# A change to a kernel

A Trainium2 kernel in raw Bass. Each change is traced through the code before it is run; then its result is given, and at the end why.

## The inputs

From the reference program:

~~~python
kernel_name = 'mk_seq_preln_d1_jaxref_r8_90b794'
~~~

The reference program's inputs, by name, type and shape:

~~~text
L0_attn_x: float32 [4, 1024, 128]
L0_attn_wq: float32 [128, 128]
L0_attn_w_down: float32 [128, 64]
L0_attn_wk_up: float32 [64, 128]
L0_attn_wv_up: float32 [64, 128]
L0_attn_wo: float32 [128, 128]
L0_ffn_gate_w: float32 [8, 128]
L0_ffn_gate_k: float32 [8, 128, 512]
L0_ffn_up_k: float32 [8, 128, 512]
L0_ffn_down_k: float32 [8, 512, 128]
L0_ffn_sh_gate: float32 [128, 256]
L0_ffn_sh_up: float32 [128, 256]
L0_ffn_sh_down: float32 [256, 128]
~~~

## The kernel

This version passes the check below. Parts that the changes do not touch are left out, as marked.

~~~python
from contextlib import ExitStack
import numpy as np
import concourse.bass as bass
from concourse import mybir
# ... lines 5 to 10 stand in the diff
P = 128
B, T, E = 4, 1024, 128
# ... lines 13 to 15 left out
NG = B * GB
L = 64
PAGE = 32
NPAGE = T // PAGE
W = 512
TC = W // P
NCH = B * T // W
# ... lines 23 to 28 stand in the diff
Q_SLOTS = ((0, 3), (1, 3), (2, 2))
SLOT_ROWS = 8 * D
# ... lines 31 to 33 left out
ROUNDS = [(c, kt) for c in range(T // W) for kt in range(TC * (c + 1))]
# ... lines 35 to 49 left out
def max_units():
    n, out = 0, []
    for slot in MAX_SLOTS:
        here = []
        for ck, qt in slot:
# ... lines 55 to 59 left out
    return out
MAX_UNITS = max_units()
# ... lines 62 to 70 stand in the diff
            return ctx.enter_context(nc.sbuf_tensor(name, shape, dt))
        def sem(name):
            return ctx.enter_context(nc.semaphore(name))
        ident = sb("ident", [P, P])
        x_all = sb("x_all", [P, NT, E])
        v_all = sb("v_all", [P, NG, TB, HG * (D + 1)])
        attn = sb("attn", [P, NG + 1, TB, HG * D])
        wg_sb = sb("wg_sb", [P, NE, F])
        wu_sb = sb("wu_sb", [P, NE, F])
        wd_sb = sb("wd_sb", [P, NE, F // P, E])
        sg_sb = sb("sg_sb", [P, FS])
        su_sb = sb("su_sb", [P, FS])
        sd_sb = sb("sd_sb", [P, FS // P, E])
# ... lines 84 to 90 stand in the diff
            if start is not None:
                at[0] = start
            v = arena[:, at[0]:at[0] + words]
            at[0] += words
            assert at[0] <= arena.shape[1]
            if dt is not F32:
                v = v.bitcast(dt)
            if len(shape) == 2:
                v = v.rearrange("p (a b) -> p a b", a=shape[0])
            elif len(shape) == 3:
                v = v.rearrange("p (a b c) -> p a b c", a=shape[0], b=shape[1])
            return v
        cos_sb = view(T, (T,), start=0)
        sin_sb = view(T, (T,))
# ... lines 105 to 118 left out
        wv_sb = view(E, (E,))
        wdn_sb = view(L, (L,))
        QK_WORDS = HG * T // 2
        q_op = [view(QK_WORDS, (HG, T), BF16, start=0 if i == 0 else None) for i in range(3)]
        k_op = [view(QK_WORDS, (HG, T), BF16) for i in range(3)]
        prob = view(3 * HG * W, (3, HG, W))
        a_tok = view(2 * W, (2, W), start=0)
# ... lines 126 to 134 stand in the diff
        mx = sb("mx", [P, 3, HG, TC])
        mx1 = sb("mx1", [P, HG, TC])
# ... lines 137 to 139 left out
        st = sb("st", [P, NT, 6])
        mean = sb("mean", [P, NT])
# ... lines 142 to 150 stand in the diff
        top_va = sb("top_va", [P, NT, NE])
# ... lines 152 to 159 stand in the diff
        s_ew = sem("expert_weights_loaded")
        s_vone = sem("v_ones_set")
        s_pc = [sem(f"page_rows_loaded{i}") for i in range(3)]
        s_st = sem("stats_done")
        s_d1 = sem("dve_step")
        s_a1 = sem("act_step")
        s_wp = sem("weights_permuted")
# ... lines 167 to 199 left out
        s_z = sem("zeroed")
        s_at = sem("attn_staged")
        s_atp = sem("attn_turned")
        s_att = sem("attn_t_ready")
# ... lines 204 to 239 stand in the diff
            sp.dma_start(wu_sb[:], up_k.rearrange("e d f -> d e f")).then_inc(s_ew, 16)
            for e in range(NE):
                sp.dma_start(wd_sb[:, e], down_k[e].rearrange("(c p) d -> p c d", p=P)).then_inc(s_ew, 16)
# ... lines 243 to 248 stand in the diff
                    sp.wait_ge(s_p2[z], n + 1)
                    for g in range(GB):
                        sp.dma_start(scr[b * GB + g, :, :, half * W:half * W + W].rearrange("a r t -> r a t"),
                                     parts[32 * g:32 * g + 32, z]).then_inc(s_sc[z], 16)
            for z in range(2):
                sp.sem_inc(s_sc[z], 1)
            with sp.Fori(0, B) as b:
                for half in range(2):
                    store_parts(b, half)
            for z in range(2):
                sp.wait_ge(s_sc[z], 16 * GB * NCH + 1)
            for i in range(3):
                for dst, src in ((q_op[i], page_q), (k_op[i], page_k)):
                    n = src.shape[0]
                    sp.dma_start(dst[MASK_ROW:MASK_ROW + n],
                                 src.bitcast(BF16).unsqueeze(1).to_broadcast([n, HG, T])).then_inc(s_pc[i], 16)
            def load(i, buf):
                row = 0
                for part, n in Q_SLOTS:
                    src = q_scr[i, part].rearrange("(d j) t -> d (j t)", d=D).unsqueeze(0)
                    sp.dma_start(q_op[buf][row:row + n * D].rearrange("r j t -> r (j t)"),
                                 src.to_broadcast([n, D, HG * T])).then_inc(s_ld[buf], 16)
                    row += n * D
                src = k_scr[i].rearrange("a (d j) t -> (a d) (j t)", d=D)
                sp.dma_start(k_op[buf][0:6 * D].rearrange("r j t -> r (j t)"),
                             src.unsqueeze(0).to_broadcast([2, 3 * D, HG * T])).then_inc(s_ld[buf], 16)
                sp.dma_start(k_op[buf][6 * D:8 * D].rearrange("r j t -> r (j t)"),
                             src[0:2 * D]).then_inc(s_ld[buf], 16)
            def max_rows(i, buf, c):
                sp.wait_ge(s_ms, (i * 2 + c + 1) * 4)
                sp.dma_start(m_scr[i, c].rearrange("a (r n) -> r a n", n=P), m_part[:, c]).then_inc(s_mw[c], 16)
                sp.wait_ge(s_mw[c], (i + 1) * 16)
# ... lines 281 to 286 left out
            def group(i, k, more):
                max_rows(i + 1, (k + 1) % 3, 0)
                max_rows(i + 1, (k + 1) % 3, 1)
                if more:
                    sp.wait_ge(s_s2, (i + 1) * NU)
                    load(i + 3, k)
            with sp.Fori(0, 4) as p:
                for k in range(3):
# ... lines 295 to 303 stand in the diff
            def own_wait(s, value):
# ... lines 305 to 310 stand in the diff
                    pool.wait_ge(s_rm[z], n + 1)
                    pool.wait_ge(s_r1[z], n + 1)
                    pool.tensor_tensor(roped[:, z], rope_a[:, z], rope_b[:, z], ALU.add).then_inc(s_rs[z], 1)
                for z in range(2):
                    pool.wait_ge(s_p1[z], n + 1)
                    pool.tensor_tensor(parts[:, z, 2], rest[:, z], parts[:, z, 1],
                                       ALU.subtract).then_inc(s_p2[z], 1)
# ... lines 318 to 322 left out
            def split(i, c):
                k = (i * 2 + c) * 4
                own_wait(s_mn, i * 2 + c + 1)
                pool.tensor_copy(m_part[:, c, 0], m_neg[:, c]).then_inc(s_ms, 1)
                pool.wait_ge(s_ms, k + 1)
                pool.tensor_tensor(m_rest[:, c], m_neg[:, c], m_part[:, c, 0], ALU.subtract).then_inc(s_ms, 1)
                own_wait(s_ms, k + 2)
                pool.tensor_copy(m_part[:, c, 1], m_rest[:, c]).then_inc(s_ms, 1)
                pool.wait_ge(s_ms, k + 3)
                pool.tensor_tensor(m_part[:, c, 2], m_rest[:, c], m_part[:, c, 1],
                                   ALU.subtract).then_inc(s_ms, 1)
            pool.wait_ge(s_vr, NCH)
# ... lines 335 to 337 left out
            def group(i, k):
                own_wait(s_pv, i * NR + 3)
                values(i + 1, (k + 1) % 3)
                for c in range(2):
                    own_wait(s_mw[c], (i + 1) * 16)
                    split(i + 1, c)
            with pool.Fori(0, (NG - 1) // 3) as p:
# ... lines 345 to 365 stand in the diff
            act.activation(rstd[:], var[:], ACT.Sqrt).then_inc(s_a1, 1)
            def turn(b, half):
                n = b * 2 + half
                act.wait_ge(s_xtp, n + 1)
                act.activation(xn_t[:, half], ps[0][:], ACT.Copy).then_inc(s_xt, 1)
            def project(b, half, last):
                n = b * 2 + half
                act.wait_ge(s_lp, n + 1)
                act.activation(lat_t[0:L, half], ps[3][0:L], ACT.Copy).then_inc(s_lt, 1)
# ... lines 375 to 382 left out
                for z in range(2):
                    act.wait_ge(s_rs[z], n + 1)
                    act.wait_ge(s_sc[z], n * 16 * GB + 1)
                    act.activation(parts[:, z, 0], roped[:, z], ACT.Copy).then_inc(s_p0[z], 1)
                for z in range(2):
                    act.wait_ge(s_r1[z], n + 2)
                    act.activation(parts[:, z, 1], rest[:, z], ACT.Copy).then_inc(s_p1[z], 1)
# ... lines 390 to 396 left out
            def exps(i, k, r):
                c, kt = ROUNDS[r]
                w = W - low(c, kt)
                for u, heads in enumerate(UNITS[r]):
# ... lines 401 to 404 left out
                    act.activation(prob[:, r % 3, heads[0]:heads[0] + len(heads), 0:w],
                                   ps[(NU * k + n) % 3][:, 0:len(heads) * w].rearrange("p (j t) -> p j t", t=w),
                                   ACT.Exp, scale=SCALE).then_inc(s_ex, 1)
# ... lines 408 to 414 stand in the diff
                    if r + 1 < NR:
                        exps(i, k, r + 1)
                    elif not last:
# ... lines 418 to 422 left out
            with act.Fori(0, (NG - 1) // 3) as p:
# ... lines 424 to 426 left out
            outputs(NG - 1, 1)
            def project_out(b, half):
# ... lines 429 to 450 stand in the diff
            def chain(ins):
                step[0] += 1
                ins.then_inc(s_d1, 1)
                dve.wait_ge(s_d1, step[0])
            def own_wait(s, value):
                dve.wait_ge(s, value)
                dve.sem_inc(s_pass[0], 1)
            for c in range(2):
                dve.memset(ps[5 + c][:], 1.0).then_inc(s_z, 1)
            dve.sem_inc(s_r1[0], 1)
# ... lines 461 to 483 stand in the diff
                a = swap.rearrange("e (g i s j) -> e s g i j", g=GB, i=D // 2, s=2)
                b_ = full.rearrange("e (g j i s) -> e s g i j", g=GB, i=D // 2, s=2)
# ... lines 486 to 492 stand in the diff
                    k = n * TC + t
                    ins = dve.tensor_scalar(xn[:, half, t * P:t * P + P], x_all[:, k],
                                            mean[:, bass.ds(k, 1)], rstd[:, bass.ds(k, 1)],
                                            ALU.subtract, ALU.mult)
                ins.then_inc(s_xn, 1)
            def project(b, half, last):
# ... lines 499 to 501 left out
                for z, (s_pj, bank) in enumerate(((s_qp, 1), (s_kp, 4))):
                    dve.wait_ge(s_pj, n + 1)
                    dve.tensor_tensor(rope_a[:, z], ps[bank][:], cos_sb[:, half * W:half * W + W], ALU.mult)
                    dve.tensor_tensor(rope_b[:, z], ps[bank + 1][:], sin_sb[:, half * W:half * W + W],
                                      ALU.mult).then_inc(s_rm[z], 1)
                for z in range(2):
                    dve.wait_ge(s_p0[z], n + 1)
                    dve.tensor_tensor(rest[:, z], roped[:, z], parts[:, z, 0], ALU.subtract).then_inc(s_r1[z], 1)
# ... lines 510 to 515 left out
            def reduce(i, slot):
                for n, ck, qt, heads in MAX_UNITS[slot]:
                    w = max_width(ck, qt)
                    dve.wait_ge(s_s1, i * NU + n + 1)
                    dve.tensor_reduce(mx[:, 0 if qt < TC else 1 + ck, heads[0]:heads[0] + len(heads), qt % TC],
                                      ps[3 + n % 2][:, 0:len(heads) * w].rearrange("p (j t) -> p j t", t=w),
                                      AX.X, ALU.max).then_inc(s_rd, 1)
# ... lines 523 to 525 left out
            def negate(i, c, event):
                dve.wait_ge(s_mi, event + 1)
                dve.tensor_scalar(m_neg[:, c], ps[7][0:HG * TC, 0:P], -1.0, None, ALU.mult).then_inc(s_mn, 1)
            def finish(i, c, place, event):
                dve.wait_ge(s_mi, event + 1)
                o = ps[7][:].rearrange("p (a e) -> p a e", e=32)
                dve.reciprocal(o_rec[:], o[:, :, D]).then_inc(s_or, 1)
                dve.wait_ge(s_or, i * 2 + (1 if c == 1 else 2))
                dve.tensor_tensor(attn[:, place, c * TC:c * TC + TC].rearrange("p t (j d) -> p (t j) d", j=HG),
                                  o[:, :, 0:D], o_rec[:].unsqueeze(2).to_broadcast([P, TC * HG, D]),
                                  ALU.mult).then_inc(s_on, 1)
# ... lines 537 to 564 left out
            dve.tensor_copy(gw_t[:], ps[3][:, 0:NE]).then_inc(s_gc, 1)
            def project_out(b, half):
                n = b * 2 + half
                k = n * TC
                dve.wait_ge(s_y, n + 1)
                dve.tensor_tensor(x_all[:, bass.ds(k, TC)], ps[1][:].rearrange("p (t e) -> p t e", e=E),
# ... lines 571 to 591 stand in the diff
                for t in range(TC):
                    ins = dve.max(top_v[:, t], logit[:, t])
                ins.then_inc(s_mxv, 1)
                own_wait(s_mxv, n + 1)
                for t in range(TC):
                    ins = dve.max_index(top_i[:, t], top_v[:, t], logit[:, t])
                ins.then_inc(s_mxi, 1)
# ... lines 599 to 648 stand in the diff
                for t in range(TC):
                    ins = pe.transpose(ps[0][:, t * P:t * P + P], xn[:, half, t * P:t * P + P], ident[:])
                ins.then_inc(s_xtp, 1)
            def project(b, half, last):
# ... lines 653 to 656 left out
                pe.matmul(ps[2][:], wq_s, xn_t[:, half], start=True, stop=True).then_inc(s_qp, 1)
                pe.matmul(ps[3][0:L], wdn_sb, xn_t[:, half], start=True, stop=True).then_inc(s_lp, 1)
                if not last:
                    turn(b + (half + 1) // 2, (half + 1) % 2)
                pe.wait_ge(s_lt, n + 1)
                pe.wait_ge(s_r1[1], n + 1)
                pe.matmul(ps[4][:], wk_p[0:L], lat_t[0:L, half], start=True, stop=True)
                pe.matmul(ps[5][:], wk_s[0:L], lat_t[0:L, half], start=True, stop=True).then_inc(s_kp, 1)
                for t in range(TC):
# ... lines 666 to 672 stand in the diff
                    project(b, half, False)
            for half in range(2):
                project(B - 1, half, half == 1)
            def max_score(i, k, n, ck, qt, heads):
                w = max_width(ck, qt)
                if not (isinstance(i, int) and i == 0 and n < 2):
# ... lines 679 to 705 left out
            def turn_max(i, c):
# ... lines 707 to 712 left out
                pe.transpose(ps[7][0:HG * TC, 0:P], src, ident[:]).then_inc(s_mi, 1)
# ... lines 714 to 717 left out
            pe.wait_ge(s_r1[0], NCH + 1)
            pe.wait_ge(s_r1[1], NCH + 1)
            pe.wait_ge(s_vr, NCH)
            pe.wait_ge(s_pc[0], 32)
            pe.wait_ge(s_ld[0], 16 * N_LD)
            for slot in range(NR):
                for n, ck, qt, heads in MAX_UNITS[slot]:
                    max_score(0, 0, n, ck, qt, heads)
            turn_max(0, 0)
# ... lines 727 to 733 stand in the diff
            def group(i, k, last):
                nk = (k + 1) % 3
                lap = 16 * N_LD
                for r in range(NR):
                    if r == 0 and not last:
                        pe.wait_ge(s_pc[nk], 32)
                        pe.wait_ge(s_ld[nk], pe_lap(i, k) * lap)
# ... lines 741 to 779 left out
            pe.transpose(ps[3][:, 0:NE], gw_row[:], ident[0:NE, 0:NE]).then_inc(s_gt, 1)
            pe.wait_ge(s_gc, 1)
            pe.sem_inc(s_atp, 2)
            def project_out(b, half):
                n = b * 2 + half
                pe.wait_ge(s_at, n + 1)
                for t in range(TC):
                    ins = pe.transpose(ps[0][:, t * P:t * P + P], a_tok[:, half, t * P:t * P + P], ident[:])
                ins.then_inc(s_atp, 1)
                pe.wait_ge(s_att, n + 1)
                pe.wait_ge(s_x1, n + 1)
                for t in range(TC):
# ... lines 792 to 802 stand in the diff
                                    start=True, stop=True)
# ... lines 804 to 838 stand in the diff
def shape_tables():
    inv = 1.0 / 10000.0 ** (np.arange(0, D, 2, dtype=np.float32) / D)
    ang = np.outer(np.arange(T, dtype=np.float32), inv)
    cos, sin = np.cos(ang).astype(np.float32), np.sin(ang).astype(np.float32)
    d = (np.arange(P) // HG) % D
    cos_t = cos[:, d // 2].T
    sin_t = sin[:, d // 2].T * np.where(d % 2 == 0, -1.0, 1.0).astype(np.float32)[:, None]
    page = np.arange(T) // PAGE
    rows = np.arange(NPAGE)[:, None]
    page_k = np.concatenate([page[None, :] == rows, np.ones((3, T))])
    page_q = np.where(page[None, :] < rows, NEG, 0.0)
    return {
        "cos_t": np.ascontiguousarray(cos_t, np.float32),
        "sin_t": np.ascontiguousarray(sin_t, np.float32),
# ... lines 853 to 859 stand in the diff
    from concourse.bass_utils import run_bass_kernel_spmd as _run
    nc = _bacc.Bacc("TRN2", target_bir_lowering=False, num_devices=1)
    arrays, args = {}, []
    given = [(n, np.ascontiguousarray(inputs[n])) for n in _INS] + list(shape_tables().items())
    for name, a in given:
        arrays[f"in_{name}_dram"] = a
        args.append(nc.dram_tensor(f"in_{name}_dram", a.shape, mybir.dt.from_np(a.dtype), kind="ExternalInput").ap())
# ... lines 867 to 870 left out
~~~

## The check

Each version is built for the chip and then run in the instruction-level simulator with its race detector on. The run must end, and the outputs must be finite and agree with the reference within bounds. A version can fail by a data race, a semaphore race, a deadlock, NaN or inf, wrong values, a read of memory that it has not written, or a refusal by the build. The simulator fills memory that was never written with NaN and refuses most reads of bytes that still belong to an earlier tile.

## Change 1, to the kernel above

~~~diff
--- before.py
+++ after.py
@@ -5,6 +5,7 @@
 F32 = mybir.dt.float32
 BF16 = mybir.dt.bfloat16
 U32 = mybir.dt.uint32
+I32 = mybir.dt.int32
 ALU = mybir.AluOpType
 ACT = mybir.ActivationFunctionType
 AX = mybir.AxisListType
@@ -23,6 +24,10 @@
 NT = B * T // P
 TB = T // P
 NE, F, FS = 8, 512, 256
+TOP = 2
+NBLK = TOP * B * T // P + NE - 1
+PLACES = NBLK * P
+MAXB = B * T // P
 EPS = 1e-5
 SCALE = 1.0 / float(np.sqrt(D))
 NEG = -1.0e30
@@ -62,9 +67,11 @@
 MAX_BEFORE = [sum(len(s) for s in MAX_UNITS[:i]) for i in range(NR + 1)]
 OT1_SLOT, OT0_SLOT, MT0_SLOT, MT1_SLOT = 1, 5, 6, 11
 def build(nc, x, wq, w_down, wk_up, wv_up, wo, gate_w, gate_k, up_k, down_k, sh_gate, sh_up, sh_down,
-          cos_t, sin_t, page_k, page_q, eye, iota8, out):
+          cos_t, sin_t, page_k, page_q, eye, before, count_t, out):
     q_scr = nc.dram_tensor("q_scr", (NG, 3, D * HG, T), BF16).ap()
     k_scr = nc.dram_tensor("k_scr", (NG, 3, D * HG, T), BF16).ap()
+    x_scr = nc.dram_tensor("x_scr", (PLACES, E), F32).ap()
+    y_scr = nc.dram_tensor("y_scr", (PLACES, E), F32).ap()
     m_scr = nc.dram_tensor("m_scr", (NG, 2, 3, HG * W), BF16).ap()
     with ExitStack() as ctx:
         def sb(name, shape, dt=F32):
@@ -84,7 +91,10 @@
         wo_sb = sb("wo_sb", [P, E])
         gw_row = sb("gw_row", [NE, E])
         gw_t = sb("gw_t", [P, NE])
-        iota_sb = sb("iota_sb", [P, NE])
+        before_sb = sb("before_sb", [P, P])
+        ones_sb = sb("ones_sb", [P, P])
+        zero_sb = sb("zero_sb", [P, E])
+        count_sb = sb("count_sb", [P, NBLK + MAXB])
         arena = sb("arena", [P, 3 * 2 * HG * T // 2 + 3 * HG * W // 1])
         at = [0]
         def view(words, shape, dt=F32, start=None):
@@ -126,9 +136,18 @@
         a_t = view(2 * W, (2, W))
         xn2 = view(2 * W, (2, W))
         xn2_c = view(2 * W, (2, W))
+        shared_at = at[0]
+        xn2_all = view(NT * E, (NT, E))
         xn2_t = view(NCH * W, (NCH, W))
         silu = view(2 * W, (2, W))
         act_t = view(2 * W, (2, W))
+        xb = view(2 * E, (2, E))
+        xb_t = view(2 * P, (2, P))
+        b_silu = view(2 * F, (2, F))
+        b_act = view(2 * F, (2, F))
+        b_act_t = view(2 * F, (2, F))
+        yb = view(2 * E, (2, E))
+        y_got = view(TOP * NT * E, (TOP, NT, E), start=shared_at)
         v_buf = sb("v_buf", [P, 3, TB, HG * (D + 1)])
         o_sb = sb("o_sb", [P, 2, W])
         o_rec = sb("o_rec", [P, TC * HG])
@@ -142,9 +161,6 @@
         var = sb("var", [P, NT])
         dif = sb("dif", [P, NT])
         rstd = sb("rstd", [P, NT])
-        mv = sb("mv", [P, TC, 2])
-        sd4 = sb("sd4", [P, TC])
-        rstd4 = sb("rstd4", [P, TC])
         logit = sb("logit", [P, TC, NE])
         top_v = sb("top_v", [P, TC, NE])
         top_i = sb("top_i", [P, TC, NE], U32)
@@ -152,8 +168,20 @@
         top_ia = sb("top_ia", [P, NT, 2])
         e_sum = sb("e_sum", [P, NT])
         top_w = sb("top_w", [P, NT, 2])
-        pick = sb("pick", [P, NT, NE])
-        comb = sb("comb", [P, NT, NE])
+        pick = [sb(f"pick{i}", [P, NT, NE]) for i in range(TOP)]
+        picked = sb("picked", [P, NT, NE])
+        total = sb("total", [P, NT, NE])
+        upto = [sb(f"upto{i}", [P, NT, NE]) for i in range(2)]
+        over_k = sb("over_k", [P, NE, MAXB])
+        blocks = sb("blocks", [P, NE])
+        b_end = [sb(f"b_end{i}", [P, NE]) for i in range(2)]
+        b_base = sb("b_base", [P, NE])
+        place = sb("place", [P, NT, NE])
+        place_f = [sb(f"place_f{i}", [P, NT]) for i in range(TOP)]
+        place_u = [sb(f"place_u{i}", [P, NT], U32) for i in range(TOP)]
+        b_past = sb("b_past", [1, NBLK, NE])
+        b_exp_f = sb("b_exp_f", [1, NBLK])
+        b_exp = sb("b_exp", [1, NBLK], I32)
         ps = [ctx.enter_context(nc.psum_tensor(f"ps{i}", [P, W], F32)) for i in range(8)]
         s_x = sem("x_loaded")
         s_w = sem("weights_loaded")
@@ -204,36 +232,57 @@
         s_y = sem("attn_projected")
         s_x1 = sem("residual_added")
         s_st2 = sem("stats2")
-        s_mv = sem("variance2")
-        s_sq = sem("deviation2")
-        s_rc = sem("rstd2")
         s_xn2 = sem("xn2_ready")
         s_xp2 = sem("xn2_turned")
         s_xc2 = sem("xn2_t_ready")
+        s_xk2 = sem("xn2_t_kept")
+        s_xk = sem("xn2_kept")
         s_lg = sem("logits")
         s_lc = sem("logits_copied")
         s_mxv = sem("top_values")
         s_mxi = sem("top_indices")
         s_tk = sem("top_kept")
-        s_cx = sem("xn2_t_kept")
         s_gt = sem("gate_w_turned")
         s_gc = sem("gate_w_t_ready")
-        s_h = sem("hidden")
-        s_si = sem("silu_ready")
-        s_ac = sem("act_ready")
-        s_dn = sem("down_added")
-        s_eo = sem("expert_added")
+        s_pk = sem("picked_ready")
+        s_cn = sem("picked_counted")
+        s_pl = sem("places_ready")
+        s_be = sem("block_experts_ready")
+        s_h = sem("shared_hidden")
+        s_si = sem("shared_silu")
+        s_ac = sem("shared_act")
+        s_dn = sem("shared_down")
+        s_sa = sem("shared_added")
+        s_xz = sem("x_scr_cleared")
+        s_xs = sem("tokens_scattered")
+        s_bl = [sem(f"block_loaded{i}") for i in range(2)]
+        s_bx = sem("block_turned")
+        s_bt = sem("block_t_ready")
+        s_bg = sem("block_gate")
+        s_bu = sem("block_up")
+        s_bs = sem("block_silu")
+        s_ba = sem("block_act")
+        s_bp = sem("block_act_turned")
+        s_bc = sem("block_act_t_ready")
+        s_bd = sem("block_down")
+        s_by = sem("block_out_copied")
+        s_bo = [sem(f"block_stored{i}") for i in range(2)]
+        s_yg = [sem(f"outputs_gathered{n}") for n in range(NCH)]
+        s_c1 = sem("first_expert_added")
+        s_c2 = sem("second_expert_added")
         s_out = sem("out_stored")
         block = ctx.enter_context(nc.Block())
         x_v = x.rearrange("b (n p) e -> p (b n) e", p=P)
         out_v = out.rearrange("b (n p) e -> p (b n) e", p=P)
+        NSH = FS // P
         N_LD = 5
         @block.sync
         def _(sp):
             sp.dma_start(x_all[:, 0:NT // 2], x_v[:, 0:NT // 2]).then_inc(s_x, 16)
             sp.dma_start(x_all[:, NT // 2:NT], x_v[:, NT // 2:NT]).then_inc(s_x, 16)
             small = [(ident[:], eye), (wq_sb, wq), (wk_sb[0:L], wk_up), (wv_sb[0:L], wv_up), (wdn_sb, w_down),
-                     (cos_sb, cos_t), (sin_sb, sin_t), (wo_sb[:], wo), (gw_row[:], gate_w), (iota_sb[:], iota8)]
+                     (cos_sb, cos_t), (sin_sb, sin_t), (wo_sb[:], wo), (gw_row[:], gate_w), (before_sb[:], before),
+                     (count_sb[:], count_t)]
             for dst, src in small:
                 sp.dma_start(dst, src).then_inc(s_w, 16)
             sp.dma_start(wg_sb[:], gate_k.rearrange("e d f -> d e f")).then_inc(s_ew, 16)
@@ -243,6 +292,9 @@
             sp.dma_start(sg_sb[:], sh_gate).then_inc(s_ew, 16)
             sp.dma_start(su_sb[:], sh_up).then_inc(s_ew, 16)
             sp.dma_start(sd_sb[:], sh_down.rearrange("(c p) d -> p c d", p=P)).then_inc(s_ew, 16)
+            sp.wait_ge(s_z, 4)
+            sp.dma_start(x_scr.rearrange("(m p) e -> p m e", p=P),
+                         zero_sb[:].unsqueeze(1).to_broadcast([P, NBLK, E])).then_inc(s_xz, 16)
             def store_parts(b, half):
                 n = b * 2 + half
                 for z, scr in enumerate((q_scr, k_scr)):
@@ -295,9 +347,28 @@
                     group(p * 3 + k, k, True)
             for i in range(12, NG - 1):
                 group(i, i % 3, i + 3 < NG)
-            with sp.Fori(0, NCH) as n:
-                sp.wait_ge(s_eo, (n + 1) * (NE + 1) + 3)
-                sp.dma_start(out_v[:, bass.ds(n * TC, TC)], x_all[:, bass.ds(n * TC, TC)]).then_inc(s_out, 16)
+            def block_in(m, par):
+                sp.dma_start(xb[:, par], x_scr[bass.ds(m * P, P), :]).then_inc(s_bl[par], 16)
+            def block_out(m, par):
+                sp.wait_ge(s_by, m + 2)
+                sp.dma_start(y_scr[bass.ds(m * P, P), :], yb[:, par]).then_inc(s_bo[par], 16)
+            sp.wait_ge(s_xs, 16 * TOP * NT)
+            for par in range(2):
+                sp.sem_inc(s_bo[par], 1)
+                block_in(par, par)
+            def slot(m, par):
+                sp.wait_ge(s_bx, m + 1)
+                block_in(m + 2, par)
+                block_out(m, par)
+            slot(0, 0)
+            with sp.Fori(0, (NBLK - 3) // 2) as p:
+                for par in (1, 0):
+                    slot(p * 2 + (1 if par else 2), par)
+            for m in range(NBLK - 2, NBLK):
+                block_out(m, m % 2)
+            for n in range(NCH):
+                sp.wait_ge(s_c2, TC * (n + 1))
+                sp.dma_start(out_v[:, n * TC:n * TC + TC], x_all[:, n * TC:n * TC + TC]).then_inc(s_out, 16)
             sp.wait_ge(s_out, 16 * NCH)
         @block.gpsimd
         def _(pool):
@@ -305,6 +376,8 @@
                 pool.wait_ge(s, value)
                 pool.sem_inc(s_pass[1], 1)
             pool.memset(v_all[:], 1.0).then_inc(s_vone, 1)
+            pool.memset(ones_sb[:], 1.0).then_inc(s_z, 1)
+            pool.memset(zero_sb[:], 0.0).then_inc(s_z, 1)
             def project(b, half):
                 n = b * 2 + half
                 for z in range(2):
@@ -345,21 +418,34 @@
                 for k in range(3):
                     group(p * 3 + k, k)
             pool.wait_ge(s_on, 2 * NG + 1)
-            pool.sem_inc(s_cx, 1)
             def stage(b, half):
                 n = b * 2 + half
                 own_wait(s_atp, n + 1)
                 pool.tensor_copy(a_tok[:, half].rearrange("p (t g e) -> p t g e", t=TC, g=GB),
                                  attn[:, bass.ds(b * GB + 1, GB), half * TC:half * TC + TC]
                                  .rearrange("p g t e -> p t g e")).then_inc(s_at, 1)
-            def keep(b, half):
-                n = b * 2 + half
-                own_wait(s_xc2, n + 1)
-                pool.tensor_copy(xn2_t[:, n], xn2_c[:, half]).then_inc(s_cx, 1)
             with pool.Fori(0, B) as b:
                 for half in range(2):
                     stage(b, half)
-                    keep(b, half)
+            with pool.Fori(0, B) as b:
+                for half in range(2):
+                    own_wait(s_xn2, b * 2 + half + 1)
+                    pool.tensor_copy(xn2_all[:, bass.ds((b * 2 + half) * TC, TC)],
+                                     xn2[:, half].rearrange("p (t e) -> p t e", e=E)).then_inc(s_xk, 1)
+            pool.wait_ge(s_xk, NCH)
+            pool.wait_ge(s_pl, 2)
+            pool.wait_ge(s_xz, 16)
+            for t in range(NT):
+                for i in range(TOP):
+                    pool.indirect_dma_start(x_scr, bass.IndirectOffsetOnAxis(ap=place_u[i][:, t:t + 1], axis=0),
+                                            xn2_all[:, t], None, bounds_check=PLACES - 1).then_inc(s_xs, 16)
+            for par in range(2):
+                pool.wait_ge(s_bo[par], 16 * ((NBLK + 1 - par) // 2) + 1)
+            for t in range(NT):
+                for i in range(TOP):
+                    pool.indirect_dma_start(y_got[:, i, t], None, y_scr,
+                                            bass.IndirectOffsetOnAxis(ap=place_u[i][:, t:t + 1], axis=0),
+                                            bounds_check=PLACES - 1).then_inc(s_yg[t // TC], 16)
         @block.scalar
         def _(act):
             act.wait_ge(s_d1, 6)
@@ -408,7 +494,7 @@
             def outputs(i, c):
                 act.wait_ge(s_pv, i * NR + (TC if c == 0 else NR) + 3)
                 act.activation(o_sb[:, c], ps[5 + c][:], ACT.Copy).then_inc(s_ob[c], 1)
-            act.wait_ge(s_z, 2)
+            act.wait_ge(s_z, 4)
             exps(0, 0, 0)
             def group(i, k, last):
                 for r in range(NR):
@@ -429,22 +515,54 @@
                 n = b * 2 + half
                 act.wait_ge(s_atp, n + 3)
                 act.activation(a_t[:, half], ps[0][:], ACT.Copy).then_inc(s_att, 1)
-                act.wait_ge(s_mv, n + 1)
-                act.activation(sd4[:], mv[:, :, 1], ACT.Sqrt).then_inc(s_sq, 1)
+            with act.Fori(0, B) as b:
+                for half in range(2):
+                    project_out(b, half)
+            act.wait_ge(s_d1, 14)
+            act.activation(rstd[:], var[:], ACT.Sqrt).then_inc(s_a1, 1)
+            def keep(b, half):
+                n = b * 2 + half
                 act.wait_ge(s_xp2, n + 1)
-                act.wait_ge(s_cx, n + 1)
                 act.activation(xn2_c[:, half], ps[2][:], ACT.Copy).then_inc(s_xc2, 1)
+                act.activation(xn2_t[:, n], ps[2][:], ACT.Copy).then_inc(s_xk2, 1)
             with act.Fori(0, B) as b:
                 for half in range(2):
-                    project_out(b, half)
-            act.wait_ge(s_d1, 8)
+                    keep(b, half)
+            act.wait_ge(s_d1, 17)
             act.activation(top_va[:], top_va[:], ACT.Exp).then_inc(s_a1, 1)
-            NS = NE * (F // P) + FS // P
             with act.Fori(0, NCH) as n:
-                for s in range(NS):
-                    act.wait_ge(s_h, n * NS + s + 1)
-                    act.wait_ge(s_ac, n * NS + s + 1)
+                for s in range(NSH):
+                    act.wait_ge(s_h, n * NSH + s + 1)
+                    act.wait_ge(s_ac, n * NSH + s + 1)
                     act.activation(silu[:, s % 2], ps[s % 2][:], ACT.Silu).then_inc(s_si, 1)
+            def block_t(m, par):
+                act.wait_ge(s_bx, m + 1)
+                act.activation(xb_t[:, par], ps[0][:, 0:P], ACT.Copy).then_inc(s_bt, 1)
+            def block_silu(m, par):
+                act.wait_ge(s_bg, m + 1)
+                if not (isinstance(m, int) and m < 2):
+                    act.wait_ge(s_ba, m - 1)
+                act.activation(b_silu[:, par], ps[1 + par][:], ACT.Silu).then_inc(s_bs, 1)
+            def block_y(m, par, lap):
+                act.wait_ge(s_bd, m + 1)
+                act.wait_ge(s_bo[par], lap * 16 + 1)
+                act.activation(yb[:, par], ps[7][:, 0:E], ACT.Copy).then_inc(s_by, 1)
+            def slot(m, par, lap):
+                block_silu(m, par)
+                if not (isinstance(m, int) and m < 2):
+                    block_y(m - 2, par, lap - 1)
+                if not (isinstance(m, int) and m + 1 >= NBLK):
+                    block_t(m + 1, 1 - par)
+            act.sem_inc(s_by, 1)
+            block_t(0, 0)
+            for m in range(2):
+                slot(m, m, 0)
+            with act.Fori(1, NBLK // 2) as p:
+                for par in range(2):
+                    slot(p * 2 + par, par, p)
+            slot(NBLK - 1, 0, NBLK // 2)
+            block_y(NBLK - 2, 1, (NBLK - 2) // 2)
+            block_y(NBLK - 1, 0, (NBLK - 1) // 2)
         @block.vector
         def _(dve):
             step = [0]
@@ -461,23 +579,25 @@
             dve.sem_inc(s_r1[1], 1)
             dve.sem_inc(s_on, 1)
             dve.sem_inc(s_ac, 2)
-            dve.sem_inc(s_eo, 3)
+            dve.sem_inc(s_sa, 1)
             dve.sem_inc(s_x1, 1)
             dve.sem_inc(s_lc, 1)
             dve.wait_ge(s_x, 32)
             with dve.Fori(0, NT) as t:
                 dve.bn_stats(st[:, t], x_all[:, t]).then_inc(s_st, 1)
             dve.wait_ge(s_st, NT)
-            chain(dve.tensor_tensor(mean[:], st[:, :, 1], st[:, :, 4], ALU.add))
-            chain(dve.tensor_tensor(dif[:], st[:, :, 1], st[:, :, 4], ALU.subtract))
-            chain(dve.tensor_tensor(var[:], st[:, :, 2], st[:, :, 5], ALU.add))
-            chain(dve.tensor_tensor(dif[:], dif[:], dif[:], ALU.mult))
-            chain(dve.tensor_scalar(var[:], var[:], 1.0 / E, EPS, ALU.mult, ALU.add))
-            chain(dve.scalar_tensor_tensor(var[:], dif[:], 0.25, var[:], ALU.mult, ALU.add))
-            dve.wait_ge(s_a1, 1)
-            dve.reciprocal(rstd[:], rstd[:]).then_inc(s_wp, 1)
-            dve.tensor_scalar(mean[:], mean[:], 0.5, None, ALU.mult).then_inc(s_wp, 1)
-            dve.wait_ge(s_w, 160)
+            def moments(turn):
+                chain(dve.tensor_tensor(mean[:], st[:, :, 1], st[:, :, 4], ALU.add))
+                chain(dve.tensor_tensor(dif[:], st[:, :, 1], st[:, :, 4], ALU.subtract))
+                chain(dve.tensor_tensor(var[:], st[:, :, 2], st[:, :, 5], ALU.add))
+                chain(dve.tensor_tensor(dif[:], dif[:], dif[:], ALU.mult))
+                chain(dve.tensor_scalar(var[:], var[:], 1.0 / E, EPS, ALU.mult, ALU.add))
+                chain(dve.scalar_tensor_tensor(var[:], dif[:], 0.25, var[:], ALU.mult, ALU.add))
+                dve.wait_ge(s_a1, turn)
+                chain(dve.reciprocal(rstd[:], rstd[:]))
+                chain(dve.tensor_scalar(mean[:], mean[:], 0.5, None, ALU.mult))
+            moments(1)
+            dve.wait_ge(s_w, 16 * 11)
             for full, perm, swap in ((wq_sb, wq_p, wq_s), (wk_sb[0:L], wk_p[0:L], wk_s[0:L])):
                 dve.tensor_copy(perm.rearrange("e (g d j) -> e g d j", g=GB, d=D),
                                 full.rearrange("e (g j d) -> e g d j", g=GB, d=D)).then_inc(s_wp, 1)
@@ -486,7 +606,6 @@
                 for s in range(2):
                     for g in range(GB):
                         dve.tensor_copy(a[:, s, g], b_[:, 1 - s, g]).then_inc(s_wp, 1)
-            dve.wait_ge(s_wp, 2)
             def normalise(b, half):
                 n = b * 2 + half
                 for t in range(TC):
@@ -571,21 +690,27 @@
                                   x_all[:, bass.ds(k, TC)], ALU.add).then_inc(s_x1, 1)
                 own_wait(s_x1, n + 2)
                 for t in range(TC):
-                    ins = dve.bn_stats(st[:, t], x_all[:, k + t])
+                    ins = dve.bn_stats(st[:, k + t], x_all[:, k + t])
                 ins.then_inc(s_st2, 1)
-                own_wait(s_st2, n + 1)
-                for t in range(TC):
-                    ins = dve.bn_aggr(mv[:, t], st[:, t])
-                ins.then_inc(s_rc, 1)
-                dve.wait_ge(s_rc, n * 2 + 1)
-                dve.tensor_scalar(mv[:, :, 1], mv[:, :, 1], EPS, None, ALU.add).then_inc(s_mv, 1)
-                dve.wait_ge(s_sq, n + 1)
-                dve.reciprocal(rstd4[:], sd4[:]).then_inc(s_rc, 1)
-                dve.wait_ge(s_rc, n * 2 + 2)
+            with dve.Fori(0, B) as b:
+                for half in range(2):
+                    project_out(b, half)
+            dve.wait_ge(s_st2, NCH)
+            moments(2)
+            def choose(b, half):
+                n = b * 2 + half
+                k = n * TC
+                if not isinstance(b, int) or n > 1:
+                    dve.wait_ge(s_xk, n - 1)
+                    dve.wait_ge(s_xp2, n - 1)
                 for t in range(TC):
                     ins = dve.tensor_scalar(xn2[:, half, t * P:t * P + P], x_all[:, k + t],
-                                            mv[:, t, 0:1], rstd4[:, t:t + 1], ALU.subtract, ALU.mult)
+                                            mean[:, bass.ds(k + t, 1)], rstd[:, bass.ds(k + t, 1)],
+                                            ALU.subtract, ALU.mult)
                 ins.then_inc(s_xn2, 1)
+            def top(b, half):
+                n = b * 2 + half
+                k = n * TC
                 dve.wait_ge(s_lg, n + 1)
                 dve.tensor_copy(logit[:], ps[3][:, 0:TC * NE].rearrange("p (t e) -> p t e", e=NE)).then_inc(s_lc, 1)
                 own_wait(s_lc, n + 2)
@@ -599,50 +724,95 @@
                 dve.tensor_copy(top_va[:, bass.ds(k, TC)], top_v[:])
                 dve.wait_ge(s_mxi, n + 1)
                 dve.tensor_copy(top_ia[:, bass.ds(k, TC)], top_i[:, :, 0:2]).then_inc(s_tk, 1)
-            with dve.Fori(0, B) as b:
-                for half in range(2):
-                    project_out(b, half)
+            choose(0, 0)
+            choose(0, 1)
+            with dve.Fori(0, B - 1) as b:
+                for half in range(2):
+                    choose(b + 1, half)
+                    top(b, half)
+            top(B - 1, 0)
+            top(B - 1, 1)
             dve.wait_ge(s_tk, NCH)
             def over(a, n=NE):
                 return a.to_broadcast([P, NT, n])
             chain(dve.tensor_copy(e_sum[:], top_va[:, :, 0]))
             chain(dve.tensor_tensor(top_va[:], top_va[:], over(e_sum[:].unsqueeze(2)), ALU.subtract))
-            dve.wait_ge(s_a1, 2)
+            every = count_sb[:, 0:NE].unsqueeze(1).to_broadcast([P, NT, NE])
+            for i in range(TOP):
+                chain(dve.tensor_tensor(pick[i][:], every, over(top_ia[:, :, i:i + 1]), ALU.is_equal))
+            dve.tensor_tensor(picked[:], pick[0][:], pick[1][:], ALU.add).then_inc(s_pk, 1)
+            dve.wait_ge(s_a1, 3)
             chain(dve.tensor_reduce(e_sum[:], top_va[:], AX.X, ALU.add))
             chain(dve.reciprocal(e_sum[:], e_sum[:]))
             chain(dve.tensor_tensor(top_w[:], top_va[:, :, 0:2], over(e_sum[:].unsqueeze(2), 2), ALU.mult))
-            every = iota_sb[:].unsqueeze(1).to_broadcast([P, NT, NE])
-            chain(dve.tensor_tensor(comb[:], every, over(top_ia[:, :, 0:1]), ALU.is_equal))
-            chain(dve.tensor_tensor(comb[:], comb[:], over(top_w[:, :, 0:1]), ALU.mult))
-            chain(dve.tensor_tensor(pick[:], every, over(top_ia[:, :, 1:2]), ALU.is_equal))
-            chain(dve.tensor_tensor(pick[:], pick[:], over(top_w[:, :, 1:2]), ALU.mult))
-            chain(dve.tensor_tensor(comb[:], comb[:], pick[:], ALU.add))
-            NS = NE * (F // P) + FS // P
+            dve.wait_ge(s_cn, 1)
+            chain(dve.tensor_copy(total[:], ps[5][:, 0:NT * NE].rearrange("p (t e) -> p t e", e=NE)))
+            a, z, k = total, 0, 1
+            while k < NT:
+                chain(dve.tensor_tensor(upto[z][:, k:NT], a[:, k:NT], a[:, 0:NT - k], ALU.add))
+                chain(dve.tensor_copy(upto[z][:, 0:k], a[:, 0:k]))
+                a, z, k = upto[z], 1 - z, 2 * k
+            chain(dve.tensor_tensor(over_k[:], a[:, NT - 1].unsqueeze(2).to_broadcast([P, NE, MAXB]),
+                                    count_sb[:, NBLK:NBLK + MAXB].unsqueeze(1).to_broadcast([P, NE, MAXB]),
+                                    ALU.is_gt))
+            chain(dve.tensor_reduce(blocks[:], over_k[:], AX.X, ALU.add))
+            c, k, y = blocks, 1, 0
+            while k < NE:
+                chain(dve.tensor_tensor(b_end[y][:, k:NE], c[:, k:NE], c[:, 0:NE - k], ALU.add))
+                chain(dve.tensor_copy(b_end[y][:, 0:k], c[:, 0:k]))
+                c, k, y = b_end[y], 2 * k, 1 - y
+            chain(dve.tensor_tensor(b_base[:], c[:], blocks[:], ALU.subtract))
+            chain(dve.tensor_scalar(b_base[:], b_base[:], float(P), None, ALU.mult))
+            chain(dve.tensor_tensor(place[:], a[:], total[:], ALU.subtract))
+            chain(dve.tensor_tensor(place[:], place[:], b_base[:].unsqueeze(1).to_broadcast([P, NT, NE]), ALU.add))
+            chain(dve.tensor_tensor(place[:], ps[4][:, 0:NT * NE].rearrange("p (t e) -> p t e", e=NE), place[:],
+                                    ALU.add))
+            for i in range(TOP):
+                chain(dve.tensor_tensor(pick[i][:], pick[i][:], place[:], ALU.mult))
+                chain(dve.tensor_reduce(place_f[i][:], pick[i][:], AX.X, ALU.add))
+                dve.tensor_copy(place_u[i][:], place_f[i][:]).then_inc(s_pl, 1)
+            chain(dve.tensor_tensor(b_past[:], c[0:1].unsqueeze(1).to_broadcast([1, NBLK, NE]),
+                                    count_sb[0:1, 0:NBLK].unsqueeze(2).to_broadcast([1, NBLK, NE]), ALU.is_le))
+            chain(dve.tensor_reduce(b_exp_f[:], b_past[:], AX.X, ALU.add))
+            dve.tensor_scalar(b_exp[:], b_exp_f[:], float(NE - 1), None, ALU.min).then_inc(s_be, 1)
             with dve.Fori(0, NCH) as n:
-                def add_expert(e):
-                    dve.wait_ge(s_dn, n * NS + min(NS, (e + 1) * (F // P)) + 2)
-                    dve.wait_ge(s_eo, n * (NE + 1) + e + 3)
-                    y = ps[4 + e % 3][:].rearrange("p (t e) -> p t e", e=E)
-                    if e < NE:
-                        for t in range(TC):
-                            k = n * TC + t
-                            ins = dve.scalar_tensor_tensor(x_all[:, k], y[:, t], comb[:, k, e:e + 1], x_all[:, k],
-                                                           ALU.mult, ALU.add)
-                    else:
-                        ins = dve.tensor_tensor(x_all[:, bass.ds(n * TC, TC)], y, x_all[:, bass.ds(n * TC, TC)],
-                                                ALU.add)
-                    ins.then_inc(s_eo, 1)
-                for s in range(NS):
-                    dve.wait_ge(s_si, n * NS + s + 1)
-                    dve.wait_ge(s_dn, n * NS + s + 1)
+                for s in range(NSH):
+                    dve.wait_ge(s_si, n * NSH + s + 1)
+                    dve.wait_ge(s_dn, n * NSH + s + 1)
                     dve.tensor_tensor(act_t[:, s % 2], silu[:, s % 2], ps[2 + s % 2][:], ALU.mult).then_inc(s_ac, 1)
-                    if s % 4 == 2 and s > 4:
-                        add_expert(s // 4 - 1)
-                add_expert(NE - 1)
-                add_expert(NE)
+                dve.wait_ge(s_dn, n * NSH + NSH + 2)
+                dve.tensor_tensor(x_all[:, bass.ds(n * TC, TC)], ps[6][:].rearrange("p (t e) -> p t e", e=E),
+                                  x_all[:, bass.ds(n * TC, TC)], ALU.add).then_inc(s_sa, 1)
+            def block_act(m, par):
+                dve.wait_ge(s_bs, m + 1)
+                dve.wait_ge(s_bu, m + 1)
+                dve.tensor_tensor(b_act[:, par], b_silu[:, par], ps[3 + par][:], ALU.mult).then_inc(s_ba, 1)
+            def block_act_t(m, par):
+                dve.wait_ge(s_bp, m + 1)
+                dve.tensor_copy(b_act_t[:, par], ps[5 + par][:]).then_inc(s_bc, 1)
+            def slot(m, par):
+                block_act(m, par)
+                if not (isinstance(m, int) and m < 1):
+                    block_act_t(m - 1, 1 - par)
+            for m in range(2):
+                slot(m, m)
+            with dve.Fori(1, NBLK // 2) as p:
+                for par in range(2):
+                    slot(p * 2 + par, par)
+            slot(NBLK - 1, 0)
+            block_act_t(NBLK - 1, 0)
+            dve.wait_ge(s_sa, NCH + 1)
+            for n in range(NCH):
+                dve.wait_ge(s_yg[n], 16 * TOP * TC)
+                for i, s_c in enumerate((s_c1, s_c2)):
+                    for t in range(n * TC, n * TC + TC):
+                        if i == 1:
+                            dve.wait_ge(s_c1, t + 1)
+                        dve.scalar_tensor_tensor(x_all[:, t], y_got[:, i, t], top_w[:, t, i:i + 1], x_all[:, t],
+                                                 ALU.mult, ALU.add).then_inc(s_c, 1)
         @block.tensor
         def _(pe):
-            pe.wait_ge(s_w, 160)
+            pe.wait_ge(s_w, 16 * 11)
             def turn(b, half):
                 n = b * 2 + half
                 pe.wait_ge(s_xn, n + 1)
@@ -666,7 +836,7 @@
                     ins = pe.matmul(ps[6][:, t * P:t * P + P], lat_t[0:L, half, t * P:t * P + P], wv_sb[0:L],
                                     start=True, stop=True)
                 ins.then_inc(s_vp, 1)
-            pe.wait_ge(s_wp, 20)
+            pe.wait_ge(s_wp, 18)
             turn(0, 0)
             with pe.Fori(0, B - 1) as b:
                 for half in range(2):
@@ -727,7 +897,7 @@
             pe.wait_ge(s_mn, 1)
             turn_max(0, 1)
             pe.sem_inc(s_pv, 3)
-            pe.wait_ge(s_z, 2)
+            pe.wait_ge(s_z, 4)
             pe.wait_ge(s_mr[0], 16)
             for u in range(len(UNITS[0])):
                 score(0, 0, 0, u)
@@ -792,11 +962,16 @@
                     ins = pe.matmul(ps[1][:, t * P:t * P + P], a_t[:, half, t * P:t * P + P], wo_sb[:],
                                     start=True, stop=True)
                 ins.then_inc(s_y, 1)
+            with pe.Fori(0, B) as b:
+                for half in range(2):
+                    project_out(b, half)
+            def route(b, half):
+                n = b * 2 + half
                 pe.wait_ge(s_xn2, n + 1)
                 for t in range(TC):
                     ins = pe.transpose(ps[2][:, t * P:t * P + P], xn2[:, half, t * P:t * P + P], ident[:])
                 ins.then_inc(s_xp2, 1)
-                pe.wait_ge(s_xc2, n + 1)
+                pe.wait_ge(s_xk2, n + 1)
                 pe.wait_ge(s_lc, n + 1)
                 for t in range(TC):
                     ins = pe.matmul(ps[3][:, t * NE:t * NE + NE], xn2_c[:, half, t * P:t * P + P], gw_t[:],
@@ -804,35 +979,79 @@
                 ins.then_inc(s_lg, 1)
             with pe.Fori(0, B) as b:
                 for half in range(2):
-                    project_out(b, half)
-            slices = [(e, c) for e in range(NE) for c in range(F // P)] + [(NE, c) for c in range(FS // P)]
-            NS = len(slices)
+                    route(b, half)
+            pe.wait_ge(s_z, 4)
+            pe.wait_ge(s_pk, 1)
+            rows = picked[:].rearrange("p t e -> p (t e)")
+            pe.matmul(ps[4][:, 0:NT * NE], before_sb[:], rows, start=True, stop=True)
+            pe.matmul(ps[5][:, 0:NT * NE], ones_sb[:], rows, start=True, stop=True).then_inc(s_cn, 1)
             pe.wait_ge(s_ew, 16 * (2 + NE + 3))
-            pe.wait_ge(s_cx, NCH + 1)
             pe.wait_ge(s_lc, NCH + 1)
             pe.sem_inc(s_dn, 2)
             with pe.Fori(0, NCH) as n:
                 def down(s):
-                    e, c = slices[s]
-                    last = c == (F // P if e < NE else FS // P) - 1
-                    pe.wait_ge(s_ac, n * NS + s + 3)
-                    wd = wd_sb[:, e, c] if e < NE else sd_sb[:, c]
-                    if c == 0:
-                        pe.wait_ge(s_eo, n * (NE + 1) + e + 1)
+                    pe.wait_ge(s_ac, n * NSH + s + 3)
+                    if s == 0:
+                        pe.wait_ge(s_sa, n + 1)
                     for t in range(TC):
-                        ins = pe.matmul(ps[4 + e % 3][:, t * P:t * P + P], act_t[:, s % 2, t * P:t * P + P], wd,
-                                        start=(c == 0 and t == 0), stop=last and t == TC - 1,
+                        ins = pe.matmul(ps[6][:, t * P:t * P + P], act_t[:, s % 2, t * P:t * P + P], sd_sb[:, s],
+                                        start=(s == 0 and t == 0), stop=(s == NSH - 1 and t == TC - 1),
                                         skip_group_check=True)
                     ins.then_inc(s_dn, 1)
-                for s, (e, c) in enumerate(slices):
-                    pe.wait_ge(s_ac, n * NS + s + 1)
-                    for w_all, w_sh, bank in ((wg_sb, sg_sb, 0), (wu_sb, su_sb, 2)):
-                        w = w_all[:, e, c * P:c * P + P] if e < NE else w_sh[:, c * P:c * P + P]
-                        ins = pe.matmul(ps[bank + s % 2][:], w, xn2_t[:, n], start=True, stop=True)
+                for s in range(NSH):
+                    pe.wait_ge(s_ac, n * NSH + s + 1)
+                    for w, bank in ((sg_sb, 0), (su_sb, 2)):
+                        ins = pe.matmul(ps[bank + s % 2][:], w[:, s * P:s * P + P], xn2_t[:, n], start=True, stop=True)
                     ins.then_inc(s_h, 1)
-                    if s > 0:
-                        down(s - 1)
-                down(NS - 1)
+                for s in range(NSH):
+                    down(s)
+            def expert(m):
+                return pe.value_load(b_exp[0:1, bass.ds(m, 1)], min_val=0, max_val=NE - 1)
+            def block_turn(m, par, lap):
+                pe.wait_ge(s_bl[par], lap * 16 + 16)
+                if not (isinstance(m, int) and m < 1):
+                    pe.wait_ge(s_bt, m)
+                pe.transpose(ps[0][:, 0:P], xb[:, par], ident[:]).then_inc(s_bx, 1)
+            def block_hidden(m, par):
+                pe.wait_ge(s_bt, m + 1)
+                if not (isinstance(m, int) and m < 2):
+                    pe.wait_ge(s_ba, m - 1)
+                e = expert(m)
+                pe.matmul(ps[1 + par][:], xb_t[:, par], wg_sb[:, e], start=True, stop=True).then_inc(s_bg, 1)
+                pe.matmul(ps[3 + par][:], xb_t[:, par], wu_sb[:, e], start=True, stop=True).then_inc(s_bu, 1)
+            def block_act_turn(m, par):
+                pe.wait_ge(s_ba, m + 1)
+                for c in range(F // P):
+                    ins = pe.transpose(ps[5 + par][:, c * P:c * P + P], b_act[:, par, c * P:c * P + P], ident[:])
+                ins.then_inc(s_bp, 1)
+            def block_down(m, par):
+                pe.wait_ge(s_bc, m + 1)
+                pe.wait_ge(s_by, m + 1)
+                e = expert(m)
+                for c in range(F // P):
+                    ins = pe.matmul(ps[7][:, 0:E], b_act_t[:, par, c * P:c * P + P], wd_sb[:, e, c],
+                                    start=(c == 0), stop=(c == F // P - 1))
+                ins.then_inc(s_bd, 1)
+            def slot(m, par, lap):
+                block_hidden(m, par)
+                if not (isinstance(m, int) and m < 2):
+                    block_down(m - 2, par)
+                if not (isinstance(m, int) and m < 1):
+                    block_act_turn(m - 1, 1 - par)
+                if not (isinstance(m, int) and m + 1 >= NBLK):
+                    block_turn(m + 1, 1 - par, lap + par)
+            pe.wait_ge(s_sa, NCH + 1)
+            pe.wait_ge(s_be, 1)
+            block_turn(0, 0, 0)
+            for m in range(2):
+                slot(m, m, 0)
+            with pe.Fori(1, NBLK // 2) as p:
+                for par in range(2):
+                    slot(p * 2 + par, par, p)
+            slot(NBLK - 1, 0, NBLK // 2)
+            block_down(NBLK - 2, 1)
+            block_act_turn(NBLK - 1, 0)
+            block_down(NBLK - 1, 0)
 _INS = ['L0_attn_x', 'L0_attn_wq', 'L0_attn_w_down', 'L0_attn_wk_up', 'L0_attn_wv_up', 'L0_attn_wo',
         'L0_ffn_gate_w', 'L0_ffn_gate_k', 'L0_ffn_up_k', 'L0_ffn_down_k', 'L0_ffn_sh_gate', 'L0_ffn_sh_up',
         'L0_ffn_sh_down']
@@ -853,7 +1072,8 @@
         "page_k": (page_k.astype(np.float32).view(np.uint32) >> 16).astype(np.uint16),
         "page_q": (page_q.astype(np.float32).view(np.uint32) >> 16).astype(np.uint16),
         "eye": np.eye(P, dtype=np.float32),
-        "iota8": np.tile(np.arange(NE, dtype=np.float32), (P, 1)),
+        "before": np.triu(np.ones((P, P), np.float32), 1),
+        "count_t": np.tile(np.concatenate([np.arange(NBLK), P * np.arange(MAXB)]).astype(np.float32), (P, 1)),
     }
 def kernel(**inputs):
     import concourse.bacc as _bacc
~~~

### Trace

1. The diff in order.
   - Constants: TOP=2, NBLK=2·32+7=71, PLACES=9088, MAXB=32.
   - DRAM: `x_scr` and `y_scr`. SBUF tables: `before_sb`, `ones_sb`, `zero_sb`, `count_sb`.
   - Arena views: `xn2_all`, `xb` through `yb`, and `y_got` from `shared_at`.
   - `mv`, `sd4`, `rstd4`, `comb` go. `pick` becomes a pair; placement buffers arrive.
   - Semaphores are replaced. SP clears `x_scr`, moves blocks and stores outputs. Pool clears, keeps, scatters and gathers.
   - Scalar: second `rstd`, `keep`, `s_d1` waits 14 and 17, block stages.
   - DVE: `moments`, `choose`/`top`, placement, block stages, final adds.
   - PE: `route`, count matmuls, shared expert, blocks. Tables: `before`, `count_t`.

2. Arena space. With HG=4 and D=8 the arena is 12288+6144=18432 words. The four 1024-word views end at 4096, `xn2_all` at 8192, `xn2_t` at 12288, `silu` and `act_t` at 14336, `xb` and `xb_t` at 14848, the three F views at 17920, and `yb` at 18176. `y_got` covers 4096 to 12288. Everything fits.

3. SBUF total in bytes per partition.
   - `ident`, `x_all`, `v_all`, `attn`: 512+16384+18432+17408=52736.
   - Expert and shared weights: 52224, giving 104960.
   - `wo`, gate and tables: 1056+1948, giving 107964.
   - Arena 73728 gives 181692. `v_buf`, `o_sb`, `o_rec`, `mx`, `mx1` give 189564.
   - The m buffers are not printed; about 3584 by their use gives 193148.
   - Stats, logits and top buffers give 196476. Placement buffers (11672) give about 208148.
   
   The usable limit is about 208 KiB, so about 4.7 KB remains. The exact sum rests partly on left-out lines, but nothing printed exceeds the limit.

4. Startup counts. `small` has 11 entries, and both readers wait `16 * 11`. `s_wp` now gets 2·(1+2·4)=18, since the two former increments moved to `chain`; PE waits 18. `s_z` gets two DVE and two Pool memsets, hence 4. These counts match.

5. Can `choose` overwrite `xn2` early? For n>1 it waits `s_xk` and `s_xp2` at n-1, so both readers of chunk n-2 are done. `xn2_c` for n is written after `s_xp2` reaches n+1. PE transposes n only after the gate matmuls of n-1, and MATMULs complete in program order. `ps[2]` is reused after `s_xk2`, which follows both copies on the strictly FIFO Scalar queue. This is closed.

6. The `s_d1` numbering needs a full count, since three Scalar waits depend on it. `chain` does `step[0] += 1`, increments `s_d1` and waits for it.
   - `moments(1)`: mean 1, dif 2, var 3, dif 4, var 5, var 6. Scalar's first wait is 6, correct. `reciprocal` is 7, mean halved is 8.
   - `moments(2)`: mean 9, dif 10, var 11, dif 12, var 13, var 14. Scalar waits 14 before the second Sqrt, correct. `reciprocal` is 15, mean halved is 16.
   - `chain(dve.tensor_copy(e_sum[:], top_va[:, :, 0]))` is 17.
   - `chain(dve.tensor_tensor(top_va[:], top_va[:], ..., ALU.subtract))` is 18.

7. Could a chain in a left-out line shift this? The old code had 6 chained moment steps, then copy 7 and subtract 8, and Scalar waited `s_d1, 8` for exactly that subtract. No hidden chain fits between them. The new code adds 2+8 steps, so the subtract is 18. Scalar's line is `act.wait_ge(s_d1, 17)`, one short.

8. What happens at 17? The copy's completion releases both sides. DVE passes its own wait and starts the subtract, reading and writing all of `top_va`. Scalar passes its wait and starts `act.activation(top_va[:], top_va[:], ACT.Exp)`, reading and writing the same 256 elements per partition. Does another wait order the pair? Scalar's preceding waits are `s_xp2` in `keep`, satisfied before the last logits. DVE's `wait_ge(s_a1, 3)` comes after the subtract, the two picks and `picked`, so it orders only the later reduce. Nothing holds Exp behind the subtract or the reverse. Engines synchronize only through semaphores, as the Trainium skill's architecture page states. This is a data race on `top_va`.

9. Does the rest of placement hold? `picked` is read after `s_pk`. `ps[4]` and `ps[5]` are read after `s_cn`. `every` covers `count_sb[:, 0:8]`, which holds 0 to 7. The prefix sum alternates `upto[0]` and `upto[1]`, and each piece is chained. `place_u` raises `s_pl` twice and Pool waits 2. Blocks number at most 71.

10. The block pipeline on SP. Blocks 0 and 1 load first, slot 0 loads 2, and 34 trips of two cover m=1 to 68, loading up to 70. Stores of 69 and 70 follow. `s_bo` ends at 36·16+1 and 35·16+1, which Pool waits for.

11. The other queues. PE in slot 2p turns 2p+1 with `s_bl[1]` at 16p+16; in slot 2p+1 it turns 2p+2 with 16(p+1)+16. `block_down(m)` waits `s_by` at m+1 with the bias of 1, met by y(m-1). Scalar's final y calls use laps 34 and 35. Block m's store needs down(m), which runs in PE slot m+2 on the block loaded just before that store's wait, so no cycle appears. `b_act` and `b_act_t` reuse is closed by PE order before `s_bg` and `s_bp`.

12. Does `y_got` overwrite live data? Scatters out of `xn2_all` finish before SP passes `s_xs` at 1024. Shared matmuls reading `xn2_t` precede the blocks on PE. Gathers wait for every block store. All three orders hold. `x_scr` is cleared before scattering through `s_xz` at 16, and every row of `y_scr` is stored before gathering.

13. Weighing. Build risks are the tight SBUF total and the register-indexed expert operands, and neither shows a printed violation. The Scalar wait at 17 against a subtract numbered 18 leaves two engines on `top_va` unordered on every schedule. It is met before the block phase. Values would also suffer, but the race detector should report the unordered pair first. The forecast is a data race.

Verdict before the run: it fails with a data race (chance of passing: 4 in 100).

### Result

The version failed with a data race.

~~~text
RaceCondition: Single-core race (core 0)
READ(top_va) without proper synchronization with prior op WRITE(top_va) which is DVE instruction #1033, but this READ is only synchronized with DVE instructions through #1032.
Prior Instruction I-3591 : DVE TensorTensor wait:S[dve_step]>=17 out=[dt.float32@top_va_set:[[256, 128], [1, 256]]] in=[dt.float32@top_va_set:[[256, 128], [1, 256]], dt.float32@e_sum_set:[[32, 128], [1, 32], [0, 8]]] op=AluOpType.subtract  update:S[dve_step]++1
Current Instruction I-2117 : ACT Activation wait:S[dve_step]>=17 out=[dt.float32@top_va_set:[[256, 128], [1, 256]]] in=[dt.float32@top_va_set:[[256, 128], [1, 256]], 0, 1, 0] func=ActivationFunctionType.Exp  update:S[act_step]++1
~~~

## Trying a fix

Steps 6 to 8 found this fault. The DVE subtract on `top_va` itself waits at 17 and brings `dve_step` to 18, while the Scalar Exp waits only at 17. That wait orders it behind instruction #1032, not #1033. The waits at 6 and 14 are right.

~~~diff
--- before.py
+++ after.py
@@ -529,5 +529,5 @@
                 for half in range(2):
                     keep(b, half)
-            act.wait_ge(s_d1, 17)
+            act.wait_ge(s_d1, 18)
             act.activation(top_va[:], top_va[:], ACT.Exp).then_inc(s_a1, 1)
             with act.Fori(0, NCH) as n:
~~~

Exp now starts after the increment attached to the subtract, and DVE needs `s_a1` only later, before its reduce, so no cycle appears. Counts and space stay as they were. The recounted biases of the shared expert and the block pipeline close their buffer reuse. The remaining risk is a second fault beyond Exp: the indirect DMAs, the expert index held in a register, or the placement values. A pass is more likely than not. Chance of passing: 80 in 100.

The patched version passed the check.

The run confirms that the wait at 18 closes the race and that no second fault stood behind it in the simulator; the patched version was not run on a chip. The patch cures the fault. It gives up only the overlap of Exp with the subtract, which was never allowed, and keeps the whole change. The indirect DMAs, the register-held expert index and the placement values, which the forecast doubted, passed too.

## Why change 1 failed

The rule comes from the code's own counting: each `chain` adds one to `s_d1`, so another engine that is ordered behind a producer by `s_d1` alone must wait for at least the count to which that producer raises it. Here the producer is the in-place subtract and the count is 18. Before the change the moments took 6 steps, the copy 7 and the subtract 8, and `act.wait_ge(s_d1, 8)` covered it.

A chip would be exposed too (not run). The architecture page of the Trainium skill says that the engines run in parallel, synchronize only through semaphores, and that unsynced access to the same memory is a real hazard. Exp could read values before the subtraction.

The trace in hindsight. The forecast of a data race was right, and steps 6 to 8 decided it. Recounting gives the same numbers, including 18432 arena words, 18 for `s_wp`, 71 blocks, 34 SP trips and 1024 for `s_xs`. Step 3 estimated the m buffers from left-out lines; the runs show that the build accepted the space, and also the register-indexed expert operands doubted in step 13. Step 7 argued around unseen chains, and the message's count on the subtract bears it out. The pass of the patched version supports steps 9 to 12 in the simulator only.

To carry over. When a change adds steps to a shared running counter such as `s_d1`, recount every hard-coded wait on it in the other engines up to the exact producer they need. A wait one short releases both engines at the same increment.
